# A change to a kernel

A Trainium2 kernel in raw Bass. Each change is traced through the code before it is run; then its result is given, and at the end why.

## The inputs

The reference program's inputs, by name, type and shape:

~~~text
x: float32 [1, 2048, 256]
ctx_1024: float32 [1, 1601, 256]
g_xattn: float32 [1]
g_ffn: float32 [1]
L0_xattn_Wq: float32 [256, 32]
L0_xattn_bq: float32 [32]
L0_xattn_Wk: float32 [256, 32]
L0_xattn_bk: float32 [32]
L0_xattn_Wv: float32 [256, 32]
L0_xattn_bv: float32 [32]
L0_xattn_Wo: float32 [32, 256]
L0_xattn_bo: float32 [256]
L0_ffn_router_w: float32 [256, 8]
L0_ffn_router_b: float32 [8]
L0_ffn_w1: float32 [8, 256, 1024]
L0_ffn_b1: float32 [8, 1024]
L0_ffn_w2: float32 [8, 1024, 256]
L0_ffn_b2: float32 [8, 256]
~~~

## The kernel

This version passes the check below. Parts that the changes do not touch are left out, as marked.

~~~python
from contextlib import ExitStack
import numpy as np
import concourse.bass as bass
from concourse import mybir
F32 = mybir.dt.float32
F32R = mybir.dt.float32r
BF16 = mybir.dt.bfloat16
F16 = mybir.dt.float16
I32 = mybir.dt.int32
U32 = mybir.dt.uint32
ALU = mybir.AluOpType
ACT = mybir.ActivationFunctionType
AX = mybir.AxisListType
P = 128
S = 2048
D = 256
KEYS = 1601
NH = 8
HD = 4
E = 8
TOPK = 512
FF = 1024
EPS = 1e-5
SCALE = 1.0 / np.sqrt(np.float32(D / NH))
QT = S // P
NC = 4
CT = QT // NC
CW = CT * P
NKT = -(-KEYS // P)
FULLKT = KEYS // P
KREST = KEYS - FULLKT * P
HG = 4
NG = NH // HG
KB = [(0, 512), (512, 512), (1024, 512), (1536, KREST)]
NKB = len(KB) * NG
MAXW = 401
MAXSTEP = 400
HALVES = CT * HG * 2
ROW_V = 28
KROW_M = 24
BITS = 30
DIGIT = 3
WAYS = 1 << DIGIT
STEPS = BITS // DIGIT
TURNS = 2
BIG = 4096.0
KD = D // P
NF = FF // P
UP_BANKS = (3, 4, 7)
NT = TOPK // P
C_ID, C_LOW, C_GRP = 0, 128, 256
C_MASK = 384
C_HEAD = 389
C_PT = 393
C_ONE = C_PT + 2 * QT
C_ALL = C_ONE + 128
C_IOTA = C_ALL
C_END = C_IOTA + TOPK
def constants():
    c = np.zeros((P, C_END), np.float32)
    r = np.arange(P)
# ... lines 62 to 74 left out
    c[:, C_PT:C_PT + 2 * QT:2] = r[:, None]
    c[:, C_PT + 1:C_PT + 2 * QT:2] = np.arange(QT)[None, :]
    c[:, C_ONE:C_ONE + P] = 1.0
    c[:, C_IOTA:] = np.arange(TOPK)[None, :]
    digits = np.arange(WAYS)[None, :] << (DIGIT * np.arange(STEPS - 1, -1, -1))[:, None]
    return c, np.ascontiguousarray(np.broadcast_to(digits.astype(np.int32), (P, STEPS, WAYS)))
def build(nc, x, ctxt, g_x, g_f, Wq, bq, Wk, bk, Wv, bv, Wo, bo, rw, rb, w1, b1, w2, b2, cf, cdigits, out, x2d):
# ... lines 82 to 86 left out
    w1_v = w1.rearrange("e (k p) f -> p e k f", p=P)
    w2_v = w2.rearrange("e (k p) h -> p e k h", p=P)
    es = ExitStack()
    with es:
        def sb(name, shape, dt=F32):
            return es.enter_context(nc.sbuf_tensor(name, shape, dt))
        def sem(name):
            return es.enter_context(nc.semaphore(name))
        cst = sb("cst", [P, C_END])
# ... lines 96 to 98 left out
        low_bf = sb("low_bf", [P, P], BF16)
        grp_bf = sb("grp_bf", [P, P], BF16)
        ones_bf = sb("ones_bf", [P, P], BF16)
        iota_h = sb("iota_h", [P, TOPK], F16)
        gates = sb("gates", [P, 2])
        tg = sb("tg", [P, 2])
        lg = sb("lg", [P, QT, E])
        b1T = sb("b1T", [P, E * NF])
        b2b = sb("b2b", [P, E, D])
        w1raw = sb("w1raw", [P, KD, FF])
        w2raw = sb("w2raw", [P, NF, D])
        w1h = sb("w1h", [P, KD, FF], F32R)
        w1l = sb("w1l", [P, KD, FF], F32R)
        w2h = sb("w2h", [P, NF, D], F32R)
        w2l = sb("w2l", [P, NF, D], F32R)
        arena = ExitStack()
        def ar(name, shape, dt=F32):
            return arena.enter_context(nc.sbuf_tensor(name, shape, dt))
# ... lines 117 to 156 left out
        with nc.sbuf_tensor("ctx_sb", [P, NKT, D], F32) as ctx_sb, nc.sbuf_tensor("ctxT", [P, KD, KEYS], F32) as ctxT:
# ... lines 158 to 164 left out
        tokh = sb("tokh", [P, KD, TOPK], F32R)
        tokl = sb("tokl", [P, KD, TOPK], F32R)
        hf = sb("hf", [P, 2, TOPK])
        h1h = sb("h1h", [P, NF, TOPK], F32R)
        h1l = sb("h1l", [P, NF, TOPK], F32R)
        onehot = sb("onehot", [P, QT, TOPK], BF16)
        biased = sb("biased", [P, 2, D])
        eo = sb("eo", [P, NT, D])
        rmax = sb("rmax", [P, QT])
        rex = sb("rex", [P, QT, E])
# ... lines 175 to 190 left out
        pos = sb("pos", [P, E * QT])
        res = sb("res", [P, E, QT])
        dat = sb("dat", [P, E, QT, 5], BF16)
        slot = sb("slot", [P, NT, 5])
        gsum = sb("gsum", [P, NT])
        gall = sb("gall", [P, E, NT])
# ... lines 197 to 200 left out
        ps = es.enter_context(nc.psum_tensor("ps", [P, 8, 512], F32))
        PV, JOB = 6, 7
# ... lines 203 to 224 left out
        s_dve = sem("vector_chain")
# ... lines 226 to 228 left out
        s_score, s_dat = sem("router_scores"), sem("score_parts")
        s_oh, s_sl, s_slt, s_idx, s_idxt = [sem(n) for n in ("onehots", "slots", "slots_taken", "indices", "indices_taken")]
        s_ip, s_im, s_ig = sem("put_indices"), sem("middle_indices"), sem("get_indices")
        s_gat, s_tr, s_th, s_tl = sem("rows_gathered"), sem("rows_transposed"), sem("rows_high"), sem("rows_low")
        s_w1in, s_w2in, s_w1h, s_w1l, s_w2h, s_w2l = [sem(n) for n in ("w1_in", "w2_in", "w1_high", "w1_low", "w2_high", "w2_low")]
        s_W1, s_hf, s_hh, s_hl = sem("up_done"), sem("h_ready"), sem("h_high"), sem("h_low")
        s_W2, s_bi, s_eo, s_put = sem("down_done"), sem("b2_added"), sem("expert_out"), sem("rows_added")
        block = es.enter_context(nc.Block())
        def kt_rows(kt):
            return P if kt < FULLKT else KREST
        def at_least(eng, s, n):
            if isinstance(n, int) and n <= 0:
                return
            eng.wait_ge(s, n)
        def apart(eng, s, n):
            at_least(eng, s, n)
            if not isinstance(n, int):
                eng.nop(nofuse=True)
        LEAD = 2
# ... lines 248 to 250 left out
        EARLY = HALVES * LEAD // NKT
        PLACE = NKT - LEAD
        LAST_BANKS = 6
        def score_bank(kt, hh, last_unit):
            return (HG * kt + hh) % LAST_BANKS if last_unit else hh % 2
        J_OT, J_XN, J_BACK, J_WO, J_Q = 1, (3, 4), 5, (6, 8), (7, 9)
        J_X2, J_R, J_L = (3, 4), 6, 8
        EARLY_ROWS = QT // 2
        FIRST_VALUES = (2, 9, 18, 26)
        BLOCKS = [("k", j, 0) for j in range(4)] + [("q", 0, 0)] + [("k", j, 1) for j in range(4)] + [("q", 0, 1)]
        ROWS_OF_UNIT = (BLOCKS.index(("q", 0, 0)) + 1, BLOCKS.index(("q", 0, 1)) + 1)
        def split_rest(eng, op, n, half, w):
            apart(eng, s_rows, n)
            apart(eng, s_c1, n + 1)
# ... lines 265 to 270 left out
        def _(sp):
# ... lines 272 to 290 left out
            sp.dma_start(digits[:, :, :], cdigits).then_inc(s_rwts, 16)
            sp.dma_start(b1_sb[:, :], b1.rearrange("e (f p) -> (e f) p", p=P)).then_inc(s_b1, 16)
            sp.dma_start(b2b[:, :, :], b2.rearrange("e h -> (e h)").partition_broadcast(P)).then_inc(s_b2, 16)
            sp.dma_start(w1raw[:, :, :], w1_v[:, 0, :, :]).then_inc(s_w1in, 16)
            sp.dma_start(w2raw[:, :, :], w2_v[:, 0, :, :]).then_inc(s_w2in, 16)
            with sp.Fori(0, NC) as c:
                sp.wait_ge(s_x1, 2 * c + 2)
                sp.dma_start(out_v[:, bass.ts(c, CT), :], xs[:, bass.ts(c, CT), :]).then_inc(s_out1, 16)
                sp.wait_ge(s_x2, c + 1)
                sp.dma_start(x2_v[:, bass.ts(c, CT), :], x2[:, :, :]).then_inc(s_x2st, 16)
            with sp.Fori(1, E) as e:
                sp.wait_ge(s_w1h, e)
                sp.wait_ge(s_w1l, e)
                sp.dma_start(w1raw[:, :, :], w1_v[:, bass.ds(e, 1), :, :]).then_inc(s_w1in, 16)
                apart(sp, s_w2h, 4 * e)
                apart(sp, s_w2l, 2 * e)
                sp.dma_start(w2raw[:, :, :], w2_v[:, bass.ds(e, 1), :, :]).then_inc(s_w2in, 16)
            sp.wait_ge(s_out1, 16 * NC)
            sp.wait_ge(s_x2st, 16 * (NC + 1))
            sp.wait_ge(s_put, 16 * NT * E)
        @block.gpsimd
        def _(pool):
# ... lines 313 to 339 left out
            def chunk(i, last, first):
                n = NKB + NG * (i + 1)
                if not last:
                    rstd(i + 1, mv1, rstd1, s_mv1, s_ve1, s_rs1)
                    add_bo(i + 1)
                    split_rest(pool, nc.gpsimd, n, 0, CW)
                    split_rows(pool, nc.gpsimd, n, CW, qrows[:, 0, bass.ts(i + 1, CW)])
                    split_rest(pool, nc.gpsimd, n + 1, 1, CW)
                if not first:
                    rstd(i - 1, mv2, rstd2, s_mv2, s_ve2, s_rs2)
                if not last:
                    split_rows(pool, nc.gpsimd, n + 1, CW, qrows[:, 1, bass.ts(i + 1, CW)])
            chunk(0, False, True)
            with pool.Fori(1, NC - 1) as i:
                chunk(i, False, False)
            chunk(NC - 1, True, False)
            rstd(NC - 1, mv2, rstd2, s_mv2, s_ve2, s_rs2)
            def w1_low(e):
                pool.wait_ge(s_w1h, e + 1)
                nc.gpsimd.tensor_tensor(w1l[:, :, :], w1raw[:, :, :], w1h[:, :, :].bitcast(F32), ALU.subtract).then_inc(s_w1l, 1)
            def w2_low(e):
                for half in range(2):
                    apart(pool, s_w2h, 4 * e + 2 * half + 2)
                    a = NF // 2 * half
                    nc.gpsimd.tensor_tensor(w2l[:, a:a + NF // 2, :], w2raw[:, a:a + NF // 2, :],
                                            w2h[:, a:a + NF // 2, :].bitcast(F32), ALU.subtract).then_inc(s_w2l, 1)
            def gather(e):
                apart(pool, s_idx, e + 1)
                nc.gpsimd.tensor_copy(idx_get[:, :], idx_new[:, :]).then_inc(s_ig, 1)
                apart(pool, s_tr, KD * e)
                apart(pool, s_ig, e + 1)
                for t in range(NT):
                    nc.gpsimd.indirect_dma_start(
                        out=toks[:, t, :], out_offset=None, in_=x2d,
                        in_offset=bass.IndirectOffsetOnAxis(ap=idx_get[:, t:t + 1], axis=0)).then_inc(s_gat, 16)
# ... lines 375 to 379 left out
            def keep_mid(e):
                apart(pool, s_gat, 16 * NT * (e + 1))
                nc.gpsimd.tensor_copy(idx_mid[:, :], idx_get[:, :]).then_inc(s_im, 1)
                apart(pool, s_im, e + 1)
            def scatter(e):
                for t in range(NT):
                    apart(pool, s_eo, NT * e + t + 1)
                    nc.gpsimd.indirect_dma_start(
                        out=out_rows, out_offset=bass.IndirectOffsetOnAxis(ap=idx_put[:, t:t + 1], axis=0),
                        in_=eo[:, t, :], in_offset=None, compute_op=ALU.add).then_inc(s_put, 16)
            w1_low(0)
            pool.wait_ge(s_score, 1)
            nc.gpsimd.tensor_copy(dat[:, :, :, 2], score[:, :, :]).then_inc(s_dat, 1)
            pool.wait_ge(s_dat, 1)
            nc.gpsimd.tensor_tensor(res[:, :, :], score[:, :, :], dat[:, :, :, 2], ALU.subtract).then_inc(s_dat, 1)
            pool.wait_ge(s_dat, 2)
            nc.gpsimd.tensor_copy(dat[:, :, :, 3], res[:, :, :]).then_inc(s_dat, 1)
            pool.wait_ge(s_dat, 3)
            nc.gpsimd.tensor_tensor(dat[:, :, :, 4], res[:, :, :], dat[:, :, :, 3], ALU.subtract).then_inc(s_dat, 1)
            w2_low(0)
            pool.wait_ge(s_x2st, 16 * (NC + 1))
            gather(0)
            keep_mid(0)
            gather(1)
            pool.wait_ge(s_out1, 16 * NC)
            def expert(e, more, more2):
                if more:
                    w1_low(e + 1)
                keep_put(e)
                if more:
                    keep_mid(e + 1)
                if more2:
                    gather(e + 2)
                scatter(e)
                if more:
                    w2_low(e + 1)
            expert(0, True, True)
            with pool.Fori(1, E - 2) as e:
                expert(e, True, True)
            expert(E - 2, True, False)
            expert(E - 1, False, False)
        @block.scalar
        def _(act):
            def take(dst, src, s):
                return nc.scalar.activation(dst, src, ACT.Copy).then_inc(s, 1)
            def qk_bias(n, half, kind, g, w, bank, s_ready, cnt_ready):
                col = NG * (kind == "k") + g
                bias = biasqk[:, col:col + 1]
# ... lines 428 to 493 left out
            def take_o(u, g):
                act.wait_ge(s_pv, NKT * (u + 1))
                take(osb[:, g, :], ps[:, PV, :], s_o)
            def take_N(c, bank=JOB):
                act.wait_ge(s_N, c + 1)
                take(onT[:, :], ps[0:NH * HD, bank, :], s_Nt)
            def take_X(c, k, bank=JOB):
                act.wait_ge(s_X, KD * c + k + 1)
                take(x2T[:, k, :], ps[:, bank, :], s_Xt)
            def take_R(c):
                act.wait_ge(s_R, c + 1)
                nc.scalar.activation(lgT[:, :], ps[0:E, JOB, :], ACT.Identity, bias=rb_sb[:, :]).then_inc(s_lgT, 1)
            def chunk(i, first, last):
                for g in range(NG):
                    for kt in range(NKT):
                        for hh in range(HG):
                            exp(i, g, kt, hh, last and g == 1)
                            if hh == 1 and g == 0 and not first and kt == J_BACK + 1:
                                take_N(i - 1)
                            if hh == 1 and g == 0 and not last:
                                if kt - 1 in J_XN:
                                    k = J_XN.index(kt - 1)
                                    act.wait_ge(s_T, KD * (i + 1) + k + 1)
                                    take(xnT[:, k, :], job, s_Tt)
                                if kt - 1 in J_Q:
                                    k = J_Q.index(kt - 1)
                                    n = NKB + NG * (i + 1) + k
                                    qk_bias(n, k, "q", k, CW, JOB, s_Q, NG * (i + 1) + k + 1)
                                if kt - 2 in J_Q:
                                    split_middle(NKB + NG * (i + 1) + J_Q.index(kt - 2), "q", CW)
                            if hh == 1 and g == 1 and not first:
                                if kt - 1 in J_X2:
                                    take_X(i - 1, J_X2.index(kt - 1))
                                if kt - 1 == J_R:
                                    take_R(i - 1)
                        if kt == 0 and not (first and g == 0):
                            take_o(2 * i + g - 1, (g - 1) % 2)
            chunk(0, True, False)
            with act.Fori(1, NC - 1) as i:
                chunk(i, False, False)
            chunk(NC - 1, False, True)
            take_o(2 * NC - 1, 1)
            def w1_high(e):
                act.wait_ge(s_w1in, 16 * (e + 1))
                take(w1h[:, :, :], w1raw[:, :, :], s_w1h)
            take_N(NC - 1, 2)
            for k in range(KD):
                take_X(NC - 1, k, k)
            take_R(NC - 1)
            act.wait_ge(s_rd, 1)
            nc.scalar.activation(rex[:, :, :], rex[:, :, :], ACT.Exp).then_inc(s_re, 1)
            w1_high(0)
            def rows_high(e):
                for k in range(KD):
                    act.wait_ge(s_tr, KD * e + k + 1)
                    take(tokh[:, k, :], ps[:, 1 + k, :], s_th)
            rows_high(0)
            def expert(e, more):
                for f in range(NF):
                    n = NF * e + f
                    bank = UP_BANKS[f % 3]
                    act.wait_ge(s_W1, n + 1)
                    at_least(act, s_hl, n - 1)
                    bias = b1T[:, bass.ds(n, 1)]
                    nc.scalar.activation(h1h[:, f, :], ps[:, bank, :], ACT.Relu, bias=bias).then_inc(s_hh, 1)
                    nc.scalar.activation(hf[:, f % 2, :], ps[:, bank, :], ACT.Relu, bias=bias).then_inc(s_hf, 1)
                if more:
                    w1_high(e + 1)
                    rows_high(e + 1)
                for t in range(NT):
                    n = NT * e + t
                    act.wait_ge(s_bi, n + 1)
                    if t == 0:
                        at_least(act, s_put, 16 * NT * e)
                    nc.scalar.activation(eo[:, t, :], biased[:, t % 2, :], ACT.Copy,
                                         scale=gall[:, bass.ds(e, 1), t]).then_inc(s_eo, 1)
            expert(0, True)
            with act.Fori(1, E - 1) as e:
                expert(e, True)
            expert(E - 1, False)
        @block.vector
        def _(dve):
            chain = [0]
            def link(ins):
                chain[0] += 1
                ins.then_inc(s_dve, 1)
                dve.wait_ge(s_dve, chain[0])
            dve.wait_ge(s_cst, 16)
            dve.wait_ge(s_zero, 1)
# ... lines 583 to 624 left out
            def xs_tile(c):
                return lambda t: xs[:, bass.ds(CT * c + t, 1), :]
# ... lines 627 to 634 left out
            def ln2_stats(c, ts=range(CT)):
                if 0 in ts:
                    apart(dve, s_x1, 2 * c + 2)
                ln_stats(c, xs_tile(c), stats2, s_st2, ts)
            def ln2_aggr(c):
                ln_aggr(c, stats2, mv2, s_st2, s_mv2)
            def ln2_apply(c, ts=range(CT)):
                if 0 in ts:
                    dve.wait_ge(s_x2st, 16 * (c + 1))
                ln_apply(c, xs_tile(c), x2, mv2, rstd2, s_rs2, s_x2, ts)
# ... lines 645 to 681 left out
            def normalise(u, c, g):
# ... lines 683 to 688 left out
                nc.vector.tensor_tensor(on[:, :, g, :, :], sums[:, :, :, 0:HD],
                                        rec[:, :, :].unsqueeze(3).to_broadcast([P, CT, HG, HD]), ALU.mult).then_inc(s_on, 1)
            def residual(c, j, bank=JOB):
                dve.wait_ge(s_W, 2 * c + j + 1)
                dve.wait_ge(s_xb, c + 1)
                rows = xs[:, bass.ds(CT * c + 2 * j, 2), :]
                nc.vector.scalar_tensor_tensor(rows, ps[:, bank, :].rearrange("p (t d) -> p t d", t=2), tg[:, 0:1], rows,
                                               ALU.mult, ALU.add).then_inc(s_x1, 1)
            def w2_high(e, piece):
                dve.wait_ge(s_w2in, 16 * (e + 1))
                if piece == 0:
                    at_least(dve, s_W2, NT * e)
                a = 2 * piece
                nc.vector.tensor_copy(w2h[:, a:a + 2, :], w2raw[:, a:a + 2, :]).then_inc(s_w2h, 1)
            def take_L(c, bank=JOB):
                dve.wait_ge(s_L, c + 1)
                nc.vector.tensor_copy(lg[:, bass.ts(c, CT), :], ps[:, bank, 0:CT * E].rearrange("p (t e) -> p t e", e=E)).then_inc(s_lg, 1)
            dve.wait_ge(s_zero, 2)
            for j in range(HALVES):
# ... lines 708 to 750 left out
            def chunk(i, first, last):
                for g in range(NG):
                    u = 2 * i + g
                    ahead = (1 - g) if last else 2
                    for kt in range(NKT):
                        halves = halves_of(kt, ahead)
                        if kt == PLACE + 1 and ahead:
                            q_full(u + 1, i + g, (g + 1) % 2)
                        for at in range(3):
                            if at < len(halves):
                                du, j = halves[at]
                                max_half(u + du, j)
                                if (du, j) == (1, HALVES - 1):
                                    max_parts(u + 1)
                            beside(i, g, u, (kt, at), first, last)
# ... lines 766 to 770 left out
            nc.vector.tensor_copy(low_bf[:, :], cst[:, C_LOW:C_LOW + P])
            nc.vector.tensor_copy(grp_bf[:, :], cst[:, C_GRP:C_GRP + P])
            nc.vector.tensor_copy(ones_bf[:, :], cst[:, C_ONE:C_ONE + P])
            nc.vector.tensor_copy(iota_h[:, :], cst[:, C_IOTA:C_IOTA + TOPK])
            normalise(2 * NC - 1, c, 1)
            residual(c, 0, 3)
            residual(c, 1, 4)
            ln2_stats(c)
            ln2_aggr(c)
            ln2_apply(c)
            for piece in range(4):
                w2_high(0, piece)
            dve.wait_ge(s_b1p, 1)
            nc.vector.tensor_copy(b1T[:, :], ps[:, 5, 0:E * NF]).then_inc(s_b1t, 1)
            take_L(c, 2)
            dve.wait_ge(s_lg, NC)
# ... lines 787 to 842 left out
            link(nc.vector.scalar_tensor_tensor(posb[:, :], runs_flat[:, P:2 * P], BIG, gteq[:, 1, :], ALU.subtract, ALU.mult))
            nc.vector.scalar_tensor_tensor(pos[:, :], posa[:, :], BIG, posb[:, :], ALU.add, ALU.add).then_inc(s_pos, 1)
            dve.wait_ge(s_pos, 1)
            def onehots(e, ts):
                for t in ts:
                    if t == 0:
                        at_least(dve, s_sl, e)
                    ins = nc.vector.tensor_scalar(onehot[:, t, :], iota_h[:, :], pos[:, bass.ds(QT * e + t, 1)], None, ALU.is_equal)
                    if t == QT - 1:
                        ins.then_inc(s_oh, 1)
            s_slot = s_dve
            ch = chain[0]
            def slots(e):
                dve.wait_ge(s_sl, e + 1)
                nc.vector.tensor_copy(slot[:, :, :], ps[:, 0, 0:5 * NT].rearrange("p (t j) -> p t j", j=5)).then_inc(s_slt, 1)
                dve.wait_ge(s_slt, e + 1)
                at_least(dve, s_ig, e)
                nc.vector.scalar_tensor_tensor(idx_new[:, :], slot[:, :, 0], float(QT), slot[:, :, 1], ALU.mult, ALU.add).then_inc(s_idx, 1)
                nc.vector.tensor_tensor(gsum[:, :], slot[:, :, 2], slot[:, :, 3], ALU.add).then_inc(s_dve, 1)
                dve.wait_ge(s_dve, ch + 2 * e + 1)
                nc.vector.tensor_tensor(gsum[:, :], gsum[:, :], slot[:, :, 4], ALU.add).then_inc(s_dve, 1)
                dve.wait_ge(s_dve, ch + 2 * e + 2)
                nc.vector.tensor_scalar(gall[:, bass.ds(e, 1), :], gsum[:, :].unsqueeze(1), tg[:, 1:2], None, ALU.mult)
            def rows_low(e):
                for k in range(KD):
                    dve.wait_ge(s_th, KD * e + k + 1)
                    nc.vector.tensor_tensor(tokl[:, k, :], ps[:, 1 + k, :], tokh[:, k, :].bitcast(F32), ALU.subtract).then_inc(s_tl, 1)
            onehots(0, range(QT))
            slots(0)
            onehots(1, range(QT))
            slots(1)
            rows_low(0)
            onehots(2, range(EARLY_ROWS))
            dve.wait_ge(s_b2, 16)
            def expert(e, more, more2, more3):
                for f in range(NF):
                    n = NF * e + f
                    dve.wait_ge(s_hf, n + 1)
                    nc.vector.tensor_tensor(h1l[:, f, :], hf[:, f % 2, :], h1h[:, f, :].bitcast(F32), ALU.subtract).then_inc(s_hl, 1)
                    if f < 2 and not (isinstance(e, int) and e == 0):
                        w2_high(e, 2 * f)
                        w2_high(e, 2 * f + 1)
                    if more2 and f < 4:
                        a = EARLY_ROWS + 2 * f
                        onehots(e + 2, range(a, a + 2))
                if more2:
                    slots(e + 2)
                if more:
                    rows_low(e + 1)
                for t in range(NT):
                    n = NT * e + t
                    if more3:
                        onehots(e + 3, range(2 * t, 2 * t + 2))
                    dve.wait_ge(s_W2, n + 1)
                    at_least(dve, s_eo, n - 1)
                    nc.vector.tensor_tensor(biased[:, t % 2, :].unsqueeze(1), ps[:, 5 + t % 2, 0:D].unsqueeze(1),
                                            b2b[:, bass.ds(e, 1), :], ALU.add).then_inc(s_bi, 1)
            expert(0, True, True, True)
            with dve.Fori(1, E - 3) as e:
                expert(e, True, True, True)
            expert(E - 3, True, True, False)
            expert(E - 2, True, False, False)
            expert(E - 1, False, False, False)
        @block.tensor
        def _(pe):
            mm = nc.tensor.matmul
# ... lines 909 to 1128 left out
            mm(ps[:, 3, 0:256], low_bf[:, :], gteq[:, :, :].rearrange("p j n -> p (j n)"), start=True, stop=True)
            mm(ps[:, 4, 0:P], ones_bf[:, :], gteq[:, 0, :], start=True, stop=True).then_inc(s_rank, 1)
            pe.wait_ge(s_dat, 4)
            pe.wait_ge(s_pos, 1)
            def fill_slots(e):
                pe.wait_ge(s_oh, e + 1)
                at_least(pe, s_slt, e)
                for s in range(NT):
                    for t in range(QT):
                        last = mm(ps[:, 0, 5 * s:5 * s + 5], onehot[:, t, P * s:P * s + P],
                                  dat[:, bass.ds(e, 1), t, :], start=(t == 0), stop=(t == QT - 1))
                last.then_inc(s_sl, 1)
            def transpose_rows(e):
                pe.wait_ge(s_gat, 16 * NT * (e + 1))
                at_least(pe, s_tl, KD * e)
                for k in range(KD):
                    for t in range(NT):
                        last = nc.tensor.transpose(ps[:, 1 + k, P * t:P * t + P], toks[:, t, P * k:P * k + P], ident)
                    last.then_inc(s_tr, 1)
            fill_slots(0)
            fill_slots(1)
            transpose_rows(0)
            def expert(e, more, more2):
                pe.wait_ge(s_w1h, e + 1)
                pe.wait_ge(s_w1l, e + 1)
                pe.wait_ge(s_th, KD * (e + 1))
                pe.wait_ge(s_tl, KD * (e + 1))
                for f in range(NF):
                    at_least(pe, s_hf, NF * e + (f - 2 if f > 2 else 0))
                    terms = [(w, r, k) for k in range(KD) for w, r in ((w1h, tokh), (w1h, tokl), (w1l, tokh))]
                    for n, (w, r, k) in enumerate(terms):
                        last = mm(ps[:, UP_BANKS[f % 3], :], w[:, k, P * f:P * f + P], r[:, k, :], start=(n == 0), stop=(n == len(terms) - 1))
                    last.then_inc(s_W1, 1)
                if more:
                    transpose_rows(e + 1)
                if more2:
                    fill_slots(e + 2)
                pe.wait_ge(s_w2h, 4 * (e + 1))
                pe.wait_ge(s_w2l, 2 * (e + 1))
                for t in range(NT):
                    at_least(pe, s_bi, NT * e + t - 1)
                    for f in range(NF):
                        if t == 0:
                            pe.wait_ge(s_hl, NF * e + f + 1)
                        for n, (h, w) in enumerate(((h1h, w2h), (h1h, w2l), (h1l, w2h))):
                            last = mm(ps[:, 5 + t % 2, 0:D], h[:, f, P * t:P * t + P], w[:, f, :],
                                      start=(f == 0 and n == 0), stop=(f == NF - 1 and n == 2))
                    last.then_inc(s_W2, 1)
            expert(0, True, True)
            with pe.Fori(1, E - 2) as e:
                expert(e, True, True)
            expert(E - 2, True, False)
            expert(E - 1, False, False)
INS = ["x", "ctx_1024", "g_xattn", "g_ffn", "L0_xattn_Wq", "L0_xattn_bq", "L0_xattn_Wk", "L0_xattn_bk", "L0_xattn_Wv",
       "L0_xattn_bv", "L0_xattn_Wo", "L0_xattn_bo", "L0_ffn_router_w", "L0_ffn_router_b", "L0_ffn_w1", "L0_ffn_b1",
       "L0_ffn_w2", "L0_ffn_b2"]
def kernel(**inputs):
# ... lines 1186 to 1190 left out
    args = [nc.dram_tensor(n, a.shape, mybir.dt.from_np(a.dtype), kind="ExternalInput").ap() for n, a in arrays.items()]
    out = nc.dram_tensor("out", (1, S, D), F32, kind="ExternalOutput").ap()
    x2d = nc.dram_tensor("x2_rows", (S, D), F32, kind="Internal").ap()
# ... lines 1194 to 1197 left out
~~~

## The check

Each version is built for the chip and then run in the instruction-level simulator with its race detector on. The run must end, and the outputs must be finite and agree with the reference within bounds. A version can fail by a data race, a semaphore race, a deadlock, NaN or inf, wrong values, a read of memory that it has not written, or a refusal by the build. The simulator fills memory that was never written with NaN and refuses most reads of bytes that still belong to an earlier tile.

## Change 1, to the kernel above

~~~diff
--- before.py
+++ after.py
@@ -48,6 +48,10 @@
 NF = FF // P
 UP_BANKS = (3, 4, 7)
 NT = TOPK // P
+PAIRS = NF // 2
+LAG = 2
+STEPS_F = NF - LAG
+DOWN = STEPS_F + NT
 C_ID, C_LOW, C_GRP = 0, 128, 256
 C_MASK = 384
 C_HEAD = 389
@@ -55,7 +59,7 @@
 C_ONE = C_PT + 2 * QT
 C_ALL = C_ONE + 128
 C_IOTA = C_ALL
-C_END = C_IOTA + TOPK
+C_END = C_IOTA + P
 def constants():
     c = np.zeros((P, C_END), np.float32)
     r = np.arange(P)
@@ -75,7 +79,7 @@
     c[:, C_PT:C_PT + 2 * QT:2] = r[:, None]
     c[:, C_PT + 1:C_PT + 2 * QT:2] = np.arange(QT)[None, :]
     c[:, C_ONE:C_ONE + P] = 1.0
-    c[:, C_IOTA:] = np.arange(TOPK)[None, :]
+    c[:, C_IOTA:] = np.arange(P)[None, :]
     digits = np.arange(WAYS)[None, :] << (DIGIT * np.arange(STEPS - 1, -1, -1))[:, None]
     return c, np.ascontiguousarray(np.broadcast_to(digits.astype(np.int32), (P, STEPS, WAYS)))
 def build(nc, x, ctxt, g_x, g_f, Wq, bq, Wk, bk, Wv, bv, Wo, bo, rw, rb, w1, b1, w2, b2, cf, cdigits, out, x2d):
@@ -99,7 +103,7 @@
         low_bf = sb("low_bf", [P, P], BF16)
         grp_bf = sb("grp_bf", [P, P], BF16)
         ones_bf = sb("ones_bf", [P, P], BF16)
-        iota_h = sb("iota_h", [P, TOPK], F16)
+        iota_b = sb("iota_b", [P, P], BF16)
         gates = sb("gates", [P, 2])
         tg = sb("tg", [P, 2])
         lg = sb("lg", [P, QT, E])
@@ -167,8 +171,13 @@
         hf = sb("hf", [P, 2, TOPK])
         h1h = sb("h1h", [P, NF, TOPK], F32R)
         h1l = sb("h1l", [P, NF, TOPK], F32R)
-        onehot = sb("onehot", [P, QT, TOPK], BF16)
-        biased = sb("biased", [P, 2, D])
+        onehot = sb("onehot", [P, QT, P], BF16)
+        hit = sb("hit", [P, QT, NT], BF16)
+        dat_hit = sb("dat_hit", [P, QT, NT, 5], BF16)
+        posi = sb("posi", [P, E * QT], I32)
+        pos_tile = sb("pos_tile", [P, E * QT], I32)
+        pos_row = sb("pos_row", [P, E * QT], I32)
+        biased = sb("biased", [P, NT, D])
         eo = sb("eo", [P, NT, D])
         rmax = sb("rmax", [P, QT])
         rex = sb("rex", [P, QT, E])
@@ -230,9 +239,12 @@
         s_oh, s_sl, s_slt, s_idx, s_idxt = [sem(n) for n in ("onehots", "slots", "slots_taken", "indices", "indices_taken")]
         s_ip, s_im, s_ig = sem("put_indices"), sem("middle_indices"), sem("get_indices")
         s_gat, s_tr, s_th, s_tl = sem("rows_gathered"), sem("rows_transposed"), sem("rows_high"), sem("rows_low")
-        s_w1in, s_w2in, s_w1h, s_w1l, s_w2h, s_w2l = [sem(n) for n in ("w1_in", "w2_in", "w1_high", "w1_low", "w2_high", "w2_low")]
+        s_w1in = [sem(f"w1_in_half{h}") for h in range(2)]
+        s_w2in = [sem(f"w2_in_half{h}") for h in range(2)]
+        s_w1h, s_w1l, s_w2h, s_w2l = [sem(n) for n in ("w1_high", "w1_low", "w2_high", "w2_low")]
+        s_hit = sem("slot_tiles_hit")
         s_W1, s_hf, s_hh, s_hl = sem("up_done"), sem("h_ready"), sem("h_high"), sem("h_low")
-        s_W2, s_bi, s_eo, s_put = sem("down_done"), sem("b2_added"), sem("expert_out"), sem("rows_added")
+        s_dn, s_bi, s_eo, s_put = sem("down_steps"), sem("b2_added"), sem("expert_out"), sem("rows_added")
         block = es.enter_context(nc.Block())
         def kt_rows(kt):
             return P if kt < FULLKT else KREST
@@ -291,20 +303,31 @@
             sp.dma_start(digits[:, :, :], cdigits).then_inc(s_rwts, 16)
             sp.dma_start(b1_sb[:, :], b1.rearrange("e (f p) -> (e f) p", p=P)).then_inc(s_b1, 16)
             sp.dma_start(b2b[:, :, :], b2.rearrange("e h -> (e h)").partition_broadcast(P)).then_inc(s_b2, 16)
-            sp.dma_start(w1raw[:, :, :], w1_v[:, 0, :, :]).then_inc(s_w1in, 16)
-            sp.dma_start(w2raw[:, :, :], w2_v[:, 0, :, :]).then_inc(s_w2in, 16)
+            def load_w1(e, half):
+                a = FF // 2 * half
+                sp.dma_start(w1raw[:, :, a:a + FF // 2], w1_v[:, e, :, a:a + FF // 2]).then_inc(s_w1in[half], 16)
+            def load_w2(e, half):
+                a = NF // 2 * half
+                sp.dma_start(w2raw[:, a:a + NF // 2, :], w2_v[:, e, a:a + NF // 2, :]).then_inc(s_w2in[half], 16)
+            for half in range(2):
+                load_w1(0, half)
+                load_w2(0, half)
             with sp.Fori(0, NC) as c:
                 sp.wait_ge(s_x1, 2 * c + 2)
                 sp.dma_start(out_v[:, bass.ts(c, CT), :], xs[:, bass.ts(c, CT), :]).then_inc(s_out1, 16)
                 sp.wait_ge(s_x2, c + 1)
                 sp.dma_start(x2_v[:, bass.ts(c, CT), :], x2[:, :, :]).then_inc(s_x2st, 16)
-            with sp.Fori(1, E) as e:
-                sp.wait_ge(s_w1h, e)
-                sp.wait_ge(s_w1l, e)
-                sp.dma_start(w1raw[:, :, :], w1_v[:, bass.ds(e, 1), :, :]).then_inc(s_w1in, 16)
-                apart(sp, s_w2h, 4 * e)
-                apart(sp, s_w2l, 2 * e)
-                sp.dma_start(w2raw[:, :, :], w2_v[:, bass.ds(e, 1), :, :]).then_inc(s_w2in, 16)
+            for e in range(1, E):
+                for half in range(2):
+                    n = PAIRS * (e - 1) + 2 * half + 2
+                    sp.wait_ge(s_w1h, n)
+                    sp.wait_ge(s_w1l, n)
+                    load_w1(e, half)
+                for half in range(2):
+                    n = PAIRS * (e - 1) + 2 * half + 2
+                    sp.wait_ge(s_w2h, n)
+                    sp.wait_ge(s_w2l, n)
+                    load_w2(e, half)
             sp.wait_ge(s_out1, 16 * NC)
             sp.wait_ge(s_x2st, 16 * (NC + 1))
             sp.wait_ge(s_put, 16 * NT * E)
@@ -352,17 +375,22 @@
             chunk(0, False, True)
             with pool.Fori(1, NC - 1) as i:
                 chunk(i, False, False)
+            def first_weights():
+                for pair in range(PAIRS):
+                    a, f = 2 * P * pair, 2 * pair
+                    pool.wait_ge(s_w1in[pair // 2], 16)
+                    nc.gpsimd.tensor_copy(w1h[:, :, a:a + 2 * P], w1raw[:, :, a:a + 2 * P]).then_inc(s_w1h, 1)
+                    pool.wait_ge(s_w2in[pair // 2], 16)
+                    nc.gpsimd.tensor_copy(w2h[:, f:f + 2, :], w2raw[:, f:f + 2, :]).then_inc(s_w2h, 1)
+                    pool.wait_ge(s_w1h, pair + 1)
+                    nc.gpsimd.tensor_tensor(w1l[:, :, a:a + 2 * P], w1raw[:, :, a:a + 2 * P],
+                                            w1h[:, :, a:a + 2 * P].bitcast(F32), ALU.subtract).then_inc(s_w1l, 1)
+                    pool.wait_ge(s_w2h, pair + 1)
+                    nc.gpsimd.tensor_tensor(w2l[:, f:f + 2, :], w2raw[:, f:f + 2, :],
+                                            w2h[:, f:f + 2, :].bitcast(F32), ALU.subtract).then_inc(s_w2l, 1)
+            first_weights()
             chunk(NC - 1, True, False)
             rstd(NC - 1, mv2, rstd2, s_mv2, s_ve2, s_rs2)
-            def w1_low(e):
-                pool.wait_ge(s_w1h, e + 1)
-                nc.gpsimd.tensor_tensor(w1l[:, :, :], w1raw[:, :, :], w1h[:, :, :].bitcast(F32), ALU.subtract).then_inc(s_w1l, 1)
-            def w2_low(e):
-                for half in range(2):
-                    apart(pool, s_w2h, 4 * e + 2 * half + 2)
-                    a = NF // 2 * half
-                    nc.gpsimd.tensor_tensor(w2l[:, a:a + NF // 2, :], w2raw[:, a:a + NF // 2, :],
-                                            w2h[:, a:a + NF // 2, :].bitcast(F32), ALU.subtract).then_inc(s_w2l, 1)
             def gather(e):
                 apart(pool, s_idx, e + 1)
                 nc.gpsimd.tensor_copy(idx_get[:, :], idx_new[:, :]).then_inc(s_ig, 1)
@@ -387,7 +415,6 @@
                     nc.gpsimd.indirect_dma_start(
                         out=out_rows, out_offset=bass.IndirectOffsetOnAxis(ap=idx_put[:, t:t + 1], axis=0),
                         in_=eo[:, t, :], in_offset=None, compute_op=ALU.add).then_inc(s_put, 16)
-            w1_low(0)
             pool.wait_ge(s_score, 1)
             nc.gpsimd.tensor_copy(dat[:, :, :, 2], score[:, :, :]).then_inc(s_dat, 1)
             pool.wait_ge(s_dat, 1)
@@ -396,28 +423,18 @@
             nc.gpsimd.tensor_copy(dat[:, :, :, 3], res[:, :, :]).then_inc(s_dat, 1)
             pool.wait_ge(s_dat, 3)
             nc.gpsimd.tensor_tensor(dat[:, :, :, 4], res[:, :, :], dat[:, :, :, 3], ALU.subtract).then_inc(s_dat, 1)
-            w2_low(0)
             pool.wait_ge(s_x2st, 16 * (NC + 1))
             gather(0)
             keep_mid(0)
             gather(1)
             pool.wait_ge(s_out1, 16 * NC)
-            def expert(e, more, more2):
-                if more:
-                    w1_low(e + 1)
+            for e in range(E):
                 keep_put(e)
-                if more:
+                if e + 1 < E:
                     keep_mid(e + 1)
-                if more2:
+                if e + 2 < E:
                     gather(e + 2)
                 scatter(e)
-                if more:
-                    w2_low(e + 1)
-            expert(0, True, True)
-            with pool.Fori(1, E - 2) as e:
-                expert(e, True, True)
-            expert(E - 2, True, False)
-            expert(E - 1, False, False)
         @block.scalar
         def _(act):
             def take(dst, src, s):
@@ -533,44 +550,40 @@
                 chunk(i, False, False)
             chunk(NC - 1, False, True)
             take_o(2 * NC - 1, 1)
-            def w1_high(e):
-                act.wait_ge(s_w1in, 16 * (e + 1))
-                take(w1h[:, :, :], w1raw[:, :, :], s_w1h)
+            def w1_high(e, pair):
+                a = 2 * P * pair
+                act.wait_ge(s_w1in[pair // 2], 16 * (e + 1))
+                act.wait_ge(s_w1l, PAIRS * (e - 1) + pair + 1)
+                take(w1h[:, :, a:a + 2 * P], w1raw[:, :, a:a + 2 * P], s_w1h)
             take_N(NC - 1, 2)
             for k in range(KD):
                 take_X(NC - 1, k, k)
             take_R(NC - 1)
             act.wait_ge(s_rd, 1)
             nc.scalar.activation(rex[:, :, :], rex[:, :, :], ACT.Exp).then_inc(s_re, 1)
-            w1_high(0)
             def rows_high(e):
                 for k in range(KD):
                     act.wait_ge(s_tr, KD * e + k + 1)
                     take(tokh[:, k, :], ps[:, 1 + k, :], s_th)
             rows_high(0)
-            def expert(e, more):
+            for e in range(E):
                 for f in range(NF):
                     n = NF * e + f
                     bank = UP_BANKS[f % 3]
                     act.wait_ge(s_W1, n + 1)
                     at_least(act, s_hl, n - 1)
-                    bias = b1T[:, bass.ds(n, 1)]
+                    bias = b1T[:, n:n + 1]
                     nc.scalar.activation(h1h[:, f, :], ps[:, bank, :], ACT.Relu, bias=bias).then_inc(s_hh, 1)
                     nc.scalar.activation(hf[:, f % 2, :], ps[:, bank, :], ACT.Relu, bias=bias).then_inc(s_hf, 1)
-                if more:
-                    w1_high(e + 1)
+                    if e + 1 < E and f % 2 == 1:
+                        w1_high(e + 1, f // 2)
+                if e + 1 < E:
                     rows_high(e + 1)
                 for t in range(NT):
-                    n = NT * e + t
-                    act.wait_ge(s_bi, n + 1)
+                    act.wait_ge(s_bi, NT * e + t + 1)
                     if t == 0:
                         at_least(act, s_put, 16 * NT * e)
-                    nc.scalar.activation(eo[:, t, :], biased[:, t % 2, :], ACT.Copy,
-                                         scale=gall[:, bass.ds(e, 1), t]).then_inc(s_eo, 1)
-            expert(0, True)
-            with act.Fori(1, E - 1) as e:
-                expert(e, True)
-            expert(E - 1, False)
+                    nc.scalar.activation(eo[:, t, :], biased[:, t, :], ACT.Copy, scale=gall[:, e, t:t + 1]).then_inc(s_eo, 1)
         @block.vector
         def _(dve):
             chain = [0]
@@ -694,12 +707,19 @@
                 rows = xs[:, bass.ds(CT * c + 2 * j, 2), :]
                 nc.vector.scalar_tensor_tensor(rows, ps[:, bank, :].rearrange("p (t d) -> p t d", t=2), tg[:, 0:1], rows,
                                                ALU.mult, ALU.add).then_inc(s_x1, 1)
-            def w2_high(e, piece):
-                dve.wait_ge(s_w2in, 16 * (e + 1))
-                if piece == 0:
-                    at_least(dve, s_W2, NT * e)
-                a = 2 * piece
-                nc.vector.tensor_copy(w2h[:, a:a + 2, :], w2raw[:, a:a + 2, :]).then_inc(s_w2h, 1)
+            def w1_low(e, pair):
+                a = 2 * P * pair
+                dve.wait_ge(s_w1h, PAIRS * e + pair + 1)
+                nc.vector.tensor_tensor(w1l[:, :, a:a + 2 * P], w1raw[:, :, a:a + 2 * P],
+                                        w1h[:, :, a:a + 2 * P].bitcast(F32), ALU.subtract).then_inc(s_w1l, 1)
+            def w2_split(e, pair):
+                f, n = 2 * pair, PAIRS * e + pair + 1
+                dve.wait_ge(s_w2in[pair // 2], 16 * (e + 1))
+                dve.wait_ge(s_dn, DOWN * (e - 1) + (DOWN if pair == PAIRS - 1 else f + 2))
+                nc.vector.tensor_copy(w2h[:, f:f + 2, :], w2raw[:, f:f + 2, :]).then_inc(s_w2h, 1)
+                dve.wait_ge(s_w2h, n)
+                nc.vector.tensor_tensor(w2l[:, f:f + 2, :], w2raw[:, f:f + 2, :],
+                                        w2h[:, f:f + 2, :].bitcast(F32), ALU.subtract).then_inc(s_w2l, 1)
             def take_L(c, bank=JOB):
                 dve.wait_ge(s_L, c + 1)
                 nc.vector.tensor_copy(lg[:, bass.ts(c, CT), :], ps[:, bank, 0:CT * E].rearrange("p (t e) -> p t e", e=E)).then_inc(s_lg, 1)
@@ -771,15 +791,13 @@
             nc.vector.tensor_copy(low_bf[:, :], cst[:, C_LOW:C_LOW + P])
             nc.vector.tensor_copy(grp_bf[:, :], cst[:, C_GRP:C_GRP + P])
             nc.vector.tensor_copy(ones_bf[:, :], cst[:, C_ONE:C_ONE + P])
-            nc.vector.tensor_copy(iota_h[:, :], cst[:, C_IOTA:C_IOTA + TOPK])
+            nc.vector.tensor_copy(iota_b[:, :], cst[:, C_IOTA:C_IOTA + P])
             normalise(2 * NC - 1, c, 1)
             residual(c, 0, 3)
             residual(c, 1, 4)
             ln2_stats(c)
             ln2_aggr(c)
             ln2_apply(c)
-            for piece in range(4):
-                w2_high(0, piece)
             dve.wait_ge(s_b1p, 1)
             nc.vector.tensor_copy(b1T[:, :], ps[:, 5, 0:E * NF]).then_inc(s_b1t, 1)
             take_L(c, 2)
@@ -843,14 +861,23 @@
             link(nc.vector.scalar_tensor_tensor(posb[:, :], runs_flat[:, P:2 * P], BIG, gteq[:, 1, :], ALU.subtract, ALU.mult))
             nc.vector.scalar_tensor_tensor(pos[:, :], posa[:, :], BIG, posb[:, :], ALU.add, ALU.add).then_inc(s_pos, 1)
             dve.wait_ge(s_pos, 1)
-            def onehots(e, ts):
-                for t in ts:
-                    if t == 0:
-                        at_least(dve, s_sl, e)
-                    ins = nc.vector.tensor_scalar(onehot[:, t, :], iota_h[:, :], pos[:, bass.ds(QT * e + t, 1)], None, ALU.is_equal)
-                    if t == QT - 1:
-                        ins.then_inc(s_oh, 1)
-            s_slot = s_dve
+            link(nc.vector.tensor_copy(posi[:, :], pos[:, :]))
+            nc.vector.tensor_scalar(pos_tile[:, :], posi[:, :], 7, None, ALU.arith_shift_right)
+            link(nc.vector.tensor_scalar(pos_row[:, :], posi[:, :], P - 1, None, ALU.bitwise_and))
+            dve.wait_ge(s_dat, 4)
+            def onehots(e, q):
+                if q == 0:
+                    at_least(dve, s_sl, e)
+                a, n = NT * q, QT * e + NT * q
+                nc.vector.tensor_tensor(onehot[:, a:a + NT, :], iota_b[:, :].unsqueeze(1).to_broadcast([P, NT, P]),
+                                        pos_row[:, n:n + NT].unsqueeze(2).to_broadcast([P, NT, P]), ALU.is_equal)
+            def hits(e):
+                at_least(dve, s_sl, e)
+                nc.vector.tensor_tensor(hit[:, :, :], pos_tile[:, QT * e:QT * e + QT].unsqueeze(2).to_broadcast([P, QT, NT]),
+                                        iota_b[:, 0:NT].unsqueeze(1).to_broadcast([P, QT, NT]), ALU.is_equal).then_inc(s_hit, 1)
+                dve.wait_ge(s_hit, e + 1)
+                nc.vector.tensor_tensor(dat_hit[:, :, :, :], dat[:, e, :, :].unsqueeze(2).to_broadcast([P, QT, NT, 5]),
+                                        hit[:, :, :].unsqueeze(3).to_broadcast([P, QT, NT, 5]), ALU.mult).then_inc(s_oh, 1)
             ch = chain[0]
             def slots(e):
                 dve.wait_ge(s_sl, e + 1)
@@ -867,42 +894,37 @@
                 for k in range(KD):
                     dve.wait_ge(s_th, KD * e + k + 1)
                     nc.vector.tensor_tensor(tokl[:, k, :], ps[:, 1 + k, :], tokh[:, k, :].bitcast(F32), ALU.subtract).then_inc(s_tl, 1)
-            onehots(0, range(QT))
-            slots(0)
-            onehots(1, range(QT))
-            slots(1)
+            for e in range(2):
+                for q in range(QT // NT):
+                    onehots(e, q)
+                hits(e)
+                slots(e)
             rows_low(0)
-            onehots(2, range(EARLY_ROWS))
             dve.wait_ge(s_b2, 16)
-            def expert(e, more, more2, more3):
+            for e in range(E):
                 for f in range(NF):
                     n = NF * e + f
                     dve.wait_ge(s_hf, n + 1)
                     nc.vector.tensor_tensor(h1l[:, f, :], hf[:, f % 2, :], h1h[:, f, :].bitcast(F32), ALU.subtract).then_inc(s_hl, 1)
-                    if f < 2 and not (isinstance(e, int) and e == 0):
-                        w2_high(e, 2 * f)
-                        w2_high(e, 2 * f + 1)
-                    if more2 and f < 4:
-                        a = EARLY_ROWS + 2 * f
-                        onehots(e + 2, range(a, a + 2))
-                if more2:
+                    if e > 0 and f < 2:
+                        w2_split(e, PAIRS - 2 + f)
+                    if e + 2 < E and f < QT // NT:
+                        onehots(e + 2, f)
+                    if e + 2 < E and f == QT // NT:
+                        hits(e + 2)
+                    if e + 1 < E and f % 2 == 1:
+                        w1_low(e + 1, f // 2)
+                    if e + 1 < E and f in (NF - 3, NF - 1):
+                        w2_split(e + 1, (f - NF + 3) // 2)
+                if e + 1 < E:
+                    rows_low(e + 1)
+                if e + 2 < E:
                     slots(e + 2)
-                if more:
-                    rows_low(e + 1)
                 for t in range(NT):
-                    n = NT * e + t
-                    if more3:
-                        onehots(e + 3, range(2 * t, 2 * t + 2))
-                    dve.wait_ge(s_W2, n + 1)
-                    at_least(dve, s_eo, n - 1)
-                    nc.vector.tensor_tensor(biased[:, t % 2, :].unsqueeze(1), ps[:, 5 + t % 2, 0:D].unsqueeze(1),
-                                            b2b[:, bass.ds(e, 1), :], ALU.add).then_inc(s_bi, 1)
-            expert(0, True, True, True)
-            with dve.Fori(1, E - 3) as e:
-                expert(e, True, True, True)
-            expert(E - 3, True, True, False)
-            expert(E - 2, True, False, False)
-            expert(E - 1, False, False, False)
+                    dve.wait_ge(s_dn, DOWN * e + STEPS_F + t + 1)
+                    at_least(dve, s_eo, NT * (e - 1) + t + 1)
+                    a = D * (t % 2)
+                    nc.vector.tensor_tensor(biased[:, t, :], ps[:, 5 + t // 2, a:a + D], b2b[:, e, :], ALU.add).then_inc(s_bi, 1)
         @block.tensor
         def _(pe):
             mm = nc.tensor.matmul
@@ -1133,10 +1155,9 @@
             def fill_slots(e):
                 pe.wait_ge(s_oh, e + 1)
                 at_least(pe, s_slt, e)
-                for s in range(NT):
-                    for t in range(QT):
-                        last = mm(ps[:, 0, 5 * s:5 * s + 5], onehot[:, t, P * s:P * s + P],
-                                  dat[:, bass.ds(e, 1), t, :], start=(t == 0), stop=(t == QT - 1))
+                for t in range(QT):
+                    last = mm(ps[:, 0, 0:5 * NT], onehot[:, t, :], dat_hit[:, t, :, :].rearrange("p s j -> p (s j)"),
+                              start=(t == 0), stop=(t == QT - 1))
                 last.then_inc(s_sl, 1)
             def transpose_rows(e):
                 pe.wait_ge(s_gat, 16 * NT * (e + 1))
@@ -1148,37 +1169,48 @@
             fill_slots(0)
             fill_slots(1)
             transpose_rows(0)
-            def expert(e, more, more2):
-                pe.wait_ge(s_w1h, e + 1)
-                pe.wait_ge(s_w1l, e + 1)
-                pe.wait_ge(s_th, KD * (e + 1))
-                pe.wait_ge(s_tl, KD * (e + 1))
+            def up(e, f):
+                n = NF * e + f
+                pe.wait_ge(s_w1h, PAIRS * e + f // 2 + 1)
+                pe.wait_ge(s_w1l, PAIRS * e + f // 2 + 1)
+                if f == 0:
+                    pe.wait_ge(s_th, KD * (e + 1))
+                    pe.wait_ge(s_tl, KD * (e + 1))
+                at_least(pe, s_hf, n - 2)
+                terms = [(w, r, k) for k in range(KD) for w, r in ((w1h, tokh), (w1h, tokl), (w1l, tokh))]
+                for m, (w, r, k) in enumerate(terms):
+                    last = mm(ps[:, UP_BANKS[f % 3], :], w[:, k, P * f:P * f + P], r[:, k, :], start=(m == 0), stop=(m == len(terms) - 1))
+                last.then_inc(s_W1, 1)
+            def down(e, f, t):
+                out_t = ps[:, 5 + t // 2, D * (t % 2):D * (t % 2) + D]
+                for m, (h, w) in enumerate(((h1h, w2h), (h1h, w2l), (h1l, w2h))):
+                    last = mm(out_t, h[:, f, P * t:P * t + P], w[:, f, :], start=(f == 0 and m == 0 and t % 2 == 0),
+                              stop=(f == NF - 1 and m == 2), skip_group_check=True)
+                return last
+            def down_ready(e, f):
+                pe.wait_ge(s_w2h, PAIRS * e + f // 2 + 1)
+                pe.wait_ge(s_w2l, PAIRS * e + f // 2 + 1)
+                pe.wait_ge(s_hl, NF * e + f + 1)
+            for e in range(E):
                 for f in range(NF):
-                    at_least(pe, s_hf, NF * e + (f - 2 if f > 2 else 0))
-                    terms = [(w, r, k) for k in range(KD) for w, r in ((w1h, tokh), (w1h, tokl), (w1l, tokh))]
-                    for n, (w, r, k) in enumerate(terms):
-                        last = mm(ps[:, UP_BANKS[f % 3], :], w[:, k, P * f:P * f + P], r[:, k, :], start=(n == 0), stop=(n == len(terms) - 1))
-                    last.then_inc(s_W1, 1)
-                if more:
-                    transpose_rows(e + 1)
-                if more2:
-                    fill_slots(e + 2)
-                pe.wait_ge(s_w2h, 4 * (e + 1))
-                pe.wait_ge(s_w2l, 2 * (e + 1))
+                    up(e, f)
+                    if f == NF - 1 and e + 1 < E:
+                        transpose_rows(e + 1)
+                    if f >= LAG:
+                        down_ready(e, f - LAG)
+                        if f == LAG:
+                            at_least(pe, s_bi, NT * e)
+                        for t in range(NT):
+                            last = down(e, f - LAG, t)
+                        last.then_inc(s_dn, 1)
+                    if f == NF - 2 and e + 2 < E:
+                        fill_slots(e + 2)
+                for f in range(NF - LAG, NF):
+                    down_ready(e, f)
                 for t in range(NT):
-                    at_least(pe, s_bi, NT * e + t - 1)
-                    for f in range(NF):
-                        if t == 0:
-                            pe.wait_ge(s_hl, NF * e + f + 1)
-                        for n, (h, w) in enumerate(((h1h, w2h), (h1h, w2l), (h1l, w2h))):
-                            last = mm(ps[:, 5 + t % 2, 0:D], h[:, f, P * t:P * t + P], w[:, f, :],
-                                      start=(f == 0 and n == 0), stop=(f == NF - 1 and n == 2))
-                    last.then_inc(s_W2, 1)
-            expert(0, True, True)
-            with pe.Fori(1, E - 2) as e:
-                expert(e, True, True)
-            expert(E - 2, True, False)
-            expert(E - 1, False, False)
+                    for f in range(NF - LAG, NF):
+                        last = down(e, f, t)
+                    last.then_inc(s_dn, 1)
 INS = ["x", "ctx_1024", "g_xattn", "g_ffn", "L0_xattn_Wq", "L0_xattn_bq", "L0_xattn_Wk", "L0_xattn_bk", "L0_xattn_Wv",
        "L0_xattn_bv", "L0_xattn_Wo", "L0_xattn_bo", "L0_ffn_router_w", "L0_ffn_router_b", "L0_ffn_w1", "L0_ffn_b1",
        "L0_ffn_w2", "L0_ffn_b2"]
~~~

### Trace

1. The diff, in order.
- Constants: `PAIRS` = 4, `LAG` = 2, `STEPS_F` = 6, `DOWN` = 10. `C_END` and the iota shrink to 128 columns.
- SBUF: `iota_b` (bf16) replaces `iota_h`. `onehot` shrinks to [P,16,128]. `hit`, `dat_hit`, `posi`, `pos_tile` and `pos_row` are new. `biased` has 4 slots.
- Semaphores: `s_w1in` and `s_w2in` become pairs, `s_hit` is new, and `s_dn` replaces `s_W2`.
- SP: weights load in halves and the expert loop is unrolled.
- Pool: `first_weights` is added; `w1_low` and `w2_low` leave.
- ACT: `w1_high` works per pair inside the f loop.
- DVE: `w1_low`, `w2_split`, new `onehots`, `hits`, and a `biased` read of banks 5 and 6 by halves.
- PE: one 20-column `fill_slots`, and `up`/`down` interleaved, with `down` into `ps[:, 5 + t // 2, D * (t % 2):...]`.

2. Constants and space. Iota values 0..127 are exact in bf16. `onehot` falls from 16384 to 4096 bytes. The additions are 128 + 640 + 3*512 + 2048 = 4352 bytes, so the total shrinks. The later tensors move relative to the arena. The arena lines are left out, so overlaps there are not judged.

3. SP halves. Does a reload overwrite live bytes? For e=1, half 0, n = 2: Pool's first two pairs are rounded and subtracted. For e=2, n = 6 and 8, from ACT and DVE pairs during expert 0. `s_w2h` reaches 4(e-1)+4 at DVE's expert e-1, f=1, before `w1` of e+1 is wanted at expert e, f=1. Each half has its own semaphore, and a second load waits for consumers that had waited for the first, so one DMA per semaphore is in flight. Closed.

4. `first_weights`. It waits 16 on loads SP issues before its `Fori`. The `w1h` copy is followed by `pool.wait_ge(s_w1h, pair + 1)` before `w1l`; `w2` likewise. The operands are SBUF only, legal for GpSimd. Pool brings all four counts to 4. ACT's first increment of `s_w1h` waits on `s_w1l` ≥ 1 and on `s_w1in` ≥ 32; the latter load was issued after `s_w1h` and `s_w1l` reached 2 or 4. DVE's `s_w2h` increments wait `s_w2in[0]` ≥ 32, likewise behind Pool. Is there a mixed-producer race? SP loads w2 for e=1 only after the w1 loop, whose last wait is `s_w1h` ≥ 4, and half 0 waits `s_w2h`, `s_w2l` ≥ 2. DVE's first split at f=5 also follows PE's down steps for expert 0, and DVE itself reaches f=5 only after PE's `up(0, 5)`. `up(0, 4)` needs `s_w1l` ≥ 3, after Pool's `w2l` of pair 1. Pool's later increments on `s_w2h` precede its `w1l` of pair 3, which `w1_high(1, ...)` and then DVE's f=5 do not all wait for by name. However, DVE's router part waits `s_dat` ≥ 4, which Pool raises after `first_weights` in its FIFO. Closed by `dve.wait_ge(s_dat, 4)`.

5. `w1_high(e + 1, f // 2)`. At f=1 ACT has waited `s_W1` ≥ 8e+2, so both column blocks of pair 0 have been read. `s_w1l` ≥ 4e+1 covers the old subtraction. At f=7, pair 3 follows `s_W1` ≥ 8e+8. DVE's `w1_low` follows through `s_w1h`. Closed.

6. `w2_split`. For expert e+1, pair 0 runs at f=5 and waits `s_dn` ≥ 10e+2, meaning down steps 0 and 1 are complete (PE f=2, 3). Pair 1 at f=7 waits 10e+4 (PE f=5). Pairs 2 and 3 run in the next expert at f=0, 1 and need 10e+6 and 10e+10, which DVE has already seen. PE's `down_ready(e, 4)` at its f=6 needs pair 2, made at DVE f=0. No cycle.

7. `onehots`/`hits`. `posi`, `pos_row` are linked; `pos_tile` precedes the linked `pos_row` in DVE's strict FIFO. An unselected row holds 4096, giving tile 32 and no hit, or, where it equals the threshold, a rank of 512 or more, giving tile 4 or above and no hit either. `hit` is read after `s_hit` ≥ e+1. `dat_hit` has three free dimensions, as the passing `normalise` multiply has. Overwriting waits `s_sl` ≥ e, after `fill_slots(e-1)`. `dat` columns 2..4 are covered by `s_dat` ≥ 4; columns 0 and 1 are written in omitted lines. Products by 0 or 1 are exact in bf16, and 20 columns land where `slots` reads. Closed on the printed lines.

8. PE order and slots. `fill_slots(e+2)` at f=6 needs `s_oh` ≥ e+3 from DVE f=4, whose ACT input comes from `up(e, 4)`. `slots(e+2)` after `rows_low(e+1)` needs `s_sl` ≥ e+3 and `s_ig` ≥ e+2, the latter from Pool's iteration e-1. `transpose_rows(e+1)` follows `up(e, 7)` on PE, so `tokh` is free. No cycle.

9. Up banks. `at_least(pe, s_hf, n - 2)` at f=0 asks 8e-2, but bank 3 was last used by f=6 of expert e-1, which needs 8e-1. Is this a race? PE has already passed `down_ready(e-1, 7)`, waiting `s_hl` ≥ 8e, and DVE raises that only after `s_hf` ≥ 8e. Banks 3 and 4 are free. Closed by that wait.

10. Down accumulation values. `start` is set for t=0 and t=2 at f=0 only. The Trainium skill's PSUM page states that a first matmul clears the written bits of its whole 2 KiB bank on the quadrants it touches. So t=1's first matmul, without start, finds clear bits in columns 256..511 and overwrites; t=0's data in columns 0..255 keeps its set bits and adds. No further start comes in that bank for the expert. The values are sound if nothing disturbs them.

11. Down evacuation. The tail is `for t in range(NT): for f in range(NF - LAG, NF): last = down(e, f, t)` and then `last.then_inc(s_dn, 1)`. DVE waits `DOWN * e + STEPS_F + t + 1` and reads `ps[:, 5 + t // 2, a:a + D]`. For e=0, `s_dn` is 6 before the tail and 7 after t=0. DVE may then read bank 5, columns 0..255. PE's next instructions are six matmuls for t=1 into bank 5, columns 256..511, with no wait between. Does any line hold PE until DVE's read ends? `s_bi` is waited only at `f == LAG`, for NT*e, before the expert's first down. Does any line hold DVE until t=1 ends? Its wait is for 7, not 8.

12. Same pair for t=2 and t=3 in bank 6: DVE is released at 9, and PE goes straight on to t=3 in bank 6. The removed code used `5 + t % 2` with `at_least(pe, s_bi, NT * e + t - 1)`, so neighbouring t lay in different banks and reuse waited. The PSUM page says a TensorE write and a VectorE read in one bank and quadrant collide even on disjoint columns, and must be semaphore-guarded by bank and quadrant. Both cover all 128 partitions, so all quadrants meet.

13. Does it overlap in time? In middle experts DVE may still be in `rows_low` and `slots` when t=0 ends. For e=7 both are skipped. After the last `h1l`, DVE goes directly to the t loop and is waiting for 77; when it comes, PE starts the six t=1 matmuls while DVE reads 256 columns from the same bank. The order is absent in every expert, and the meeting is likely in the last.

14. Remaining places. `biased[:, t, :]` waits `s_eo` ≥ 4(e-1)+t+1, and `eo` still waits `s_put`. `gall` for e is written before the `s_bi` increments of that expert. Bank 5's `b1T` read precedes `s_hl` ≥ 1. All closed.

15. Weighing. The handshakes for weights, slots, rows and up banks close. One fault stands: banks 5 and 6 are each shared by two row tiles, and DVE evacuates the first while PE writes the second, unordered. It is a PSUM bank conflict; the byte ranges are disjoint, so a detector that judged only by bytes would let it through with right values. The forecast is a data race by bank conflict, with some doubt on that point.

Verdict before the run: it fails with a data race (chance of passing: 36 in 100).

### Result

The version failed with a data race.

~~~text
PsumBankConflict: PSUM bank conflict (core 0): DVE READ(ps) and the earlier PE WRITE(ps) both use PSUM bank 5, partitions 0-31, and nothing orders them: the earlier instruction is PE instruction #1827 and engine DVE is only synchronized with PE instructions through #1821.
Prior Instruction I-6888 :  PE Matmult out=[dt.float32@ps_set+2816:[[4096, 128], [1, 256]]] in=[dt.float32r@w2h_set+1792:[[2048, 128], [1, 256]], dt.float32r@h1l_set+3712:[[4096, 128], [1, 128]]] start_tensor_calc=False stop_tensor_calc=True tile_size=(128, 128) tile_position=(0, 0)  update:S[down_steps]++1
Current Instruction I-3651 : DVE TensorTensor wait:S[down_steps]>=7 out=[dt.float32@biased_set:[[1024, 128], [1, 256]]] in=[dt.float32@ps_set+2560:[[4096, 128], [1, 256]], dt.float32@b2b_set:[[2048, 128], [1, 256]]] op=AluOpType.add  update:S[b2_added]++1
~~~

## Trying a fix

Steps 11 and 12 found this fault. The message shows DVE released by `down_steps` >= 7 for bank 5's first half, while PE #1827 writes the second half (offset 2816), synchronized only through #1821: six matmuls. The repair must wait for each bank's last step, 8 and 10, covering both pairs.

~~~diff
--- before.py
+++ after.py
@@ -922,5 +922,5 @@
                     slots(e + 2)
                 for t in range(NT):
-                    dve.wait_ge(s_dn, DOWN * e + STEPS_F + t + 1)
+                    dve.wait_ge(s_dn, DOWN * e + STEPS_F + 2 * (t // 2) + 2)
                     at_least(dve, s_eo, NT * (e - 1) + t + 1)
                     a = D * (t % 2)
~~~

For t = 0 and 1 DVE now waits for the step that ends bank 5, and for t = 2 and 3 for the one that ends bank 6. The PE tail has no wait on DVE, so no cycle arises, and the next expert's first `down` still waits for `s_bi`. The counts 10e+8 and 10e+10 are reached. The remaining risk is a later fault in experts 1 to 7 that this early stop hid, or one resting on omitted lines. Chance of passing: 88 in 100.

The patched version passed the check.

The run confirms that waits for 8 and 10 (plus 10e) satisfy the check; the patched version was not run on a chip. It cures the fault and keeps the packed banks, giving up only the overlap of a bank's first evacuation with its second tile's matmuls. The `down_ready` calls just before step 11's tail do wait for DVE, on `s_hl` and, from expert 1 on, on `s_w2h` and `s_w2l`; DVE raises all of these before its t loop, so there is no cycle. The wait on DVE's side is not the only repair: PE could instead wait for `s_bi` between a bank's tiles (not run).

## Why change 1 failed

The deciding rule is the PSUM page's: a TensorE write and a VectorE read are kept apart by bank and quadrant, even at disjoint columns. On a chip an overlap would be harmful too: that page reports `PSUM_COLLISION` and mostly wrong data for colliding readers (this kernel on a chip: not run). Before the change, alternating banks and the `s_bi` guard on reuse protected these lines.

The trace in hindsight. Steps 11 and 12 decided it and hold. Two details elsewhere are wrong. Step 4 calls `s_w1h` ≥ 4 the last wait of SP's w1 loop for e=1; the last is the wait for `s_w1l` ≥ 4, on the next line. Step 3's "during expert 0" holds for the w1 counts 6 and 8, but `s_w2h` reaches 8 only in DVE's expert 1, at f=1. The result settles step 15's doubt: the detector judges by bank, not only by bytes. The report came in expert 0, so step 13's timing of the last expert was not needed. Step 7's "An unselected row holds 4096" and the first two `dat` columns rest on left-out lines; step 2 left arena overlaps unjudged. The patched version passed, so the check found no second fault behind the first.

To carry over. When two accumulation tiles share a PSUM bank and a quadrant, a count that covers only the tile being read is not enough. Check that each read is ordered against every matmul into that bank and quadrant: either the reader waits for the matmuls, or PE waits for the read before it writes there again.
